# A change to a kernel

A Trainium2 kernel in raw Bass. Each change is traced through the code before it is run; then its result is given, and at the end why.

## The inputs

From the reference program:

~~~python
kernel_name = 'mk_seq_preln_d1_jaxref_r8_7dd5a8'
~~~

The reference program's inputs, by name, type and shape:

~~~text
L0_attn_x: float32 [8, 512, 128]
L0_attn_A: float32 [128, 128]
L0_attn_B: float32 [128, 128]
L0_attn_C: float32 [128, 128]
L0_attn_gamma: float32 [128]
L0_attn_beta: float32 [128]
L0_ffn_Wqkv: float32 [6, 128, 3072]
L0_ffn_q_scale: float32 [6, 64]
L0_ffn_k_scale: float32 [6, 64]
L0_ffn_Wo: float32 [6, 1024, 128]
L0_ffn_ln_g: float32 [6, 128]
L0_ffn_ln_b: float32 [6, 128]
L0_ffn_W1: float32 [6, 128, 682]
L0_ffn_b1: float32 [6, 682]
L0_ffn_W2: float32 [6, 341, 128]
L0_ffn_b2: float32 [6, 128]
~~~

## The kernel

This version passes the check below.

~~~python
from contextlib import ExitStack
import numpy as np
import concourse.bass as bass
from concourse import mybir
ALU = mybir.AluOpType
ACT = mybir.ActivationFunctionType
AX_X = mybir.AxisListType.X
F32 = mybir.dt.float32
BF16 = mybir.dt.bfloat16
I32 = mybir.dt.int32
P = 128
BATCH, SEQ, D = 8, 512, 128
DEPTH, HEADS, DH, WIN = 6, 16, 64, 32
INNER = HEADS * DH
FF = int(D * 4 * 2 / 3)
FT = [(0, 128), (128, 128), (256, FF - 256)]
NW = SEQ // WIN
FW = 64
NC = SEQ // FW
CH = BATCH * FW
GB = P // WIN
NG = BATCH // GB
HP = HEADS // 2
ROUND = 4
TILES = NC * ROUND
TB = CH // P
EPS = 1e-5
MASKED = -1e30
MAGIC = 0x5F3759DF
NEWTON = 3
NSTEPS = 2 + 3 * NEWTON
SCALE = 8.0
TURNS = DEPTH * NC
NT = TURNS * ROUND
def rsqrt(eng, x, bits, half, y, sem, base):
    eng.tensor_scalar(bits, x.bitcast(I32), 1, None, ALU.logical_shift_right).then_inc(sem, 1)
    eng.wait_ge(sem, base + 1)
    eng.tensor_scalar(y.bitcast(I32), bits, -1, MAGIC, ALU.mult, ALU.add).then_inc(sem, 1)
    n = 2
    for _ in range(NEWTON):
        eng.wait_ge(sem, base + n)
        eng.tensor_tensor(half, y, y, ALU.mult).then_inc(sem, 1)
        eng.wait_ge(sem, base + n + 1)
        eng.scalar_tensor_tensor(out=half, in0=half, scalar=-0.5, in1=x, op0=ALU.mult, op1=ALU.mult).then_inc(sem, 1)
        eng.wait_ge(sem, base + n + 2)
        eng.scalar_tensor_tensor(out=y, in0=half, scalar=1.5, in1=y, op0=ALU.add, op1=ALU.mult).then_inc(sem, 1)
        n += 3
class Steps:
    def __init__(self, eng, sem, base):
        self.eng, self.sem, self.base, self.n = eng, sem, base, 0
    def __call__(self, ins):
        ins.then_inc(self.sem, 1)
        self.n += 1
        self.eng.wait_ge(self.sem, self.base + self.n)
def layernorm(eng, step, src, dst, c, t4, bits):
    shape = [P, TB, D]
    mean, var, half, r = (t4[:, i, :] for i in range(4))
    step(eng.tensor_reduce(mean, src, AX_X, ALU.add))
    step(eng.tensor_scalar(mean, mean, 1.0 / D, None, ALU.mult))
    step(eng.tensor_tensor(dst, src, mean.unsqueeze(2).to_broadcast(shape), ALU.subtract))
    step(eng.tensor_tensor(c, dst, dst, ALU.mult))
    step(eng.tensor_reduce(var, c, AX_X, ALU.add))
    step(eng.tensor_scalar(var, var, 1.0 / D, EPS, ALU.mult, ALU.add))
    rsqrt(eng, var, bits, half, r, step.sem, step.base + step.n)
    step.n += NSTEPS
    eng.wait_ge(step.sem, step.base + step.n)
    step(eng.tensor_tensor(dst, dst, r.unsqueeze(2).to_broadcast(shape), ALU.mult))
LN_STEPS = 7 + NSTEPS
POST_STEPS = 1 + LN_STEPS + 3 + LN_STEPS
KEEP = 512
AT_OUTPUT, AT_INPUT, AT_XN = 3, 38, 54
DMA_W1 = 1 + 2 * len(FT)
DMA_W2 = len(FT) + 1
def build(nc, a):
    with ExitStack() as ctx:
        def sb(name, shape, dt=F32):
            return ctx.enter_context(nc.sbuf_tensor(name, shape, dt))
        def sem(name):
            return ctx.enter_context(nc.semaphore(name))
        ident = sb("ident", [P, P])
        ident_bf = sb("ident_bf", [P, P], BF16)
        mask = sb("mask", [P, NW * DH], BF16)
        x1 = sb("x1", [P, NC, TB, D])
        xa = sb("xa", [P, BATCH, 1 + SEQ])
        xb = sb("xb", [P, BATCH, 1 + SEQ])
        w_qk = sb("w_qk", [P, 2, 2, INNER])
        w_v = sb("w_v", [P, HP, D])
        w_o = sb("w_o", [P, HP, D])
        w_vo = sb("w_vo", [P, 2, HP, D])
        w_1 = sb("w_1", [P, 2 * FF])
        w_2 = sb("w_2", [P, 3, D])
        tab = sb("tab", [P, 2, 4, DH])
        qks = sb("qks", [P, 2, 4, DH])
        vec = sb("vec", [P, 9])
        xs = sb("xs", [P, ROUND, P])
        cosp = sb("cosp", [P, 2, 2, INNER])
        sinp = sb("sinp", [P, 2, INNER])
        sq = sb("sq", [P, 2, INNER])
        ss = sb("ss", [P, 2 * HEADS + TB])
        rbits = sb("rbits", [P, 2 * HEADS + TB], I32)
        rhalf = sb("rhalf", [P, 2 * HEADS + TB])
        rr = sb("rr", [P, 2, 2 * HEADS + TB])
        qT = sb("qT", [P, HP, P])
        kT = sb("kT", [P, NG, HP, GB, 2 * WIN])
        sh = sb("sh", [P, INNER])
        ex = sb("ex", [P, INNER])
        pn = sb("pn", [P, INNER])
        pT = sb("pT", [P, INNER])
        mx = sb("mx", [P, HEADS])
        esum = sb("esum", [P, HEADS])
        rsum = sb("rsum", [P, HEADS])
        xtm = sb("xtm", [P, NG, 2, D])
        px = sb("px", [P, HEADS, P])
        xc = sb("xc", [P, CH])
        xe = sb("xe", [P, CH])
        xr = sb("xr", [P, TB, D])
        xn = sb("xn", [P, TB, D])
        xf = sb("xf", [P, CH])
        stat = sb("stat", [P, TB, 6])
        aggr = sb("aggr", [P, TB, 2])
        shift = sb("shift", [P, TB])
        ge = sb("ge", [P, 3, CH])
        hh = sb("hh", [P, 3, CH])
        mask_f = ex
        flat = cosp.rearrange("p a c n -> p (a c n)")
        xn_tm = flat[:, 0:2 * CH].rearrange("p (r j d) -> p r j d", r=2, j=TB)
        xn_fm = flat[:, 2 * CH:4 * CH].rearrange("p (r n) -> p r n", r=2)
        hb = flat[:, 4 * CH:6 * CH].rearrange("p (r t b) -> p r t b", r=2, b=BATCH)
        lnc = sq[:, 0, 0:CH].rearrange("p (j d) -> p j d", j=TB)
        lno = sq[:, 1, 0:CH].rearrange("p (j d) -> p j d", j=TB)
        lnd = sinp[:, 0, 0:CH].rearrange("p (j d) -> p j d", j=TB)
        hs = px.rearrange("p h n -> p (h n)")[:, 0:CH]
        abc = qT[:, 0:3, :]
        abcT = qT[:, 3:6, :]
        gam = sh[:, 0:D]
        bet = sh[:, D:2 * D]
        t4 = sb("t4", [P, 4, TB])
        b4 = sb("b4", [P, TB], I32)
        fin = w_v.rearrange("p (r j) d -> p r j d", r=2)
        ps = ctx.enter_context(nc.psum_tensor("ps", [P, 8, 512], F32))
        R = ps[:, 0:2, :]
        S = ps[:, 2:4, :].rearrange("p a (h k) -> p (a h) k", k=DH)
        S0 = ps[:, 2, 0:P]
        S1 = ps[:, 3, 0:P]
        G = lambda k: ps[:, 4 + k, :]
        consts_in = sem("consts_in")
        abc_in = sem("abc_in")
        x_in = [sem(f"x_in{c}") for c in range(NC)]
        zeroed = sem("zeroed")
        tables_ready = sem("tables_ready")
        abc_turned = sem("abc_turned")
        abc_out = sem("abc_out")
        ln1_step = sem("ln1_step")
        ln1_turned = sem("ln1_turned")
        xn_out = sem("xn_out")
        pre_started = sem("pre_started")
        pre_done = sem("pre_done")
        h_done = sem("h_done")
        hs_done = sem("hs_done")
        hs_turned = sem("hs_turned")
        post_step = sem("post_step")
        post_turned = sem("post_turned")
        wq_in = sem("wq_in")
        wk_in = sem("wk_in")
        wv_in = sem("wv_in")
        wo_in = sem("wo_in")
        ln_in = sem("ln_in")
        w1_in = sem("w1_in")
        w2_in = sem("w2_in")
        tab_in = [sem(f"tab_in{i}") for i in range(2)]
        tab_ready = [sem(f"tab_ready{i}") for i in range(2)]
        xs_ready = sem("xs_ready")
        q_done = sem("q_done")
        k_done = sem("k_done")
        q_roped = sem("q_roped")
        k_roped = sem("k_roped")
        sq_done = sem("sq_done")
        ssq_done = sem("ssq_done")
        norm_step = sem("norm_step")
        rot_added = sem("rot_added")
        rot_ready = sem("rot_ready")
        turned = sem("turned")
        turn_evac = sem("turn_evac")
        sims_done = sem("sims_done")
        max_done = sem("max_done")
        centered = sem("centered")
        exp_done = sem("exp_done")
        esum_done = sem("esum_done")
        recip_done = sem("recip_done")
        weighed = sem("weighed")
        p_turned = sem("p_turned")
        xt_done = sem("xt_done")
        xt_evac = sem("xt_evac")
        px_done = sem("px_done")
        px_evac = sem("px_evac")
        vo_done = sem("vo_done")
        vo_evac = sem("vo_evac")
        y_done = sem("y_done")
        y_added = sem("y_added")
        xc_ready = sem("xc_ready")
        rows_done = sem("rows_done")
        rows_evac = sem("rows_evac")
        stat_step = sem("stat_step")
        shift_done = sem("shift_done")
        xn_ready = sem("xn_ready")
        cols_done = sem("cols_done")
        affine_done = sem("affine_done")
        gate_done = sem("gate_done")
        gelu_done = sem("gelu_done")
        a_done = sem("a_done")
        glu_done = sem("glu_done")
        fy_done = sem("fy_done")
        x_updated = sem("x_updated")
        end_read = sem("end_read")
        end_turned = sem("end_turned")
        end_added = sem("end_added")
        out_done = [sem(f"out_done{i}") for i in range(2)]
        block = ctx.enter_context(nc.Block())
        def tile(n):
            return 0 <= n < NT
        def turn_of(s, lag):
            T = (s - lag) // ROUND
            return T if (s - lag) % ROUND == 0 and 0 <= T < TURNS else None
        def layer_of(s):
            L = (s - 2) // TILES
            return L if (s - 2) % TILES == 0 and 0 <= L < DEPTH else None
        def leaving(s):
            c = (s - 4 * (TURNS - NC) - 15) // ROUND
            return c if s % ROUND == 3 and 0 <= c < NC - 1 else None
        FIRST_OUT = TURNS - NC + 4
        Q_BANKS, K_BANKS = (1, 2), (3, 0)
        TURN_ORDER = Q_BANKS + K_BANKS
        GATE_BANKS = (1, 2, 0)
        VALUES = ((11, 0, 2), (12, 1, 1), (12, 2, 2))
        LAST = 4 * (TURNS - 1) + 14
        normed = lambda s: min(s, NT) * (NSTEPS + 1)
        window = lambda n: n // ROUND % NC * 2 + n % ROUND // 2
        batches = lambda n: slice(GB * (n % NG), GB * (n % NG) + GB)
        tile_cols = lambda n: slice(1 + WIN * window(n), 1 + WIN * window(n) + WIN)
        tile_cols_before = lambda n: slice(WIN * window(n), WIN * window(n) + WIN)
        turn_cols = lambda T: slice(1 + FW * (T % NC), 1 + FW * (T % NC) + FW)
        turn_cols_before = lambda T: slice(FW * (T % NC), FW * (T % NC) + FW)
        def after(eng, signal, value):
            if value > 0:
                eng.wait_ge(signal, value)
        @block.sync
        def _(eng):
            for name, dst in (("ident", ident[:, :]), ("mask", mask_f[:, :])):
                eng.dma_start(dst, a[name]).then_inc(consts_in, 16)
            for i, name in enumerate("ABC"):
                eng.dma_start(abc[:, i, :], a["L0_attn_" + name]).then_inc(abc_in, 16)
            for name, dst in (("L0_attn_gamma", gam), ("L0_attn_beta", bet)):
                eng.dma_start(dst, a[name].rearrange("(o d) -> o d", o=1).to_broadcast([P, D])).then_inc(abc_in, 16)
            for c in range(NC):
                for r in range(2):
                    eng.dma_start(x1[FW * r:FW * r + FW, c, :, :],
                                  a["L0_attn_x"].rearrange("(g r) (c t) d -> r c t g d", r=2, t=FW)[r, c]).then_inc(x_in[c], 16)
            def load_qk(L):
                if L >= 2:
                    eng.wait_ge(k_done, TILES * (L - 1))
                for i, signal in enumerate((wq_in, wk_in)):
                    eng.dma_start(w_qk[:, L % 2, i, :], a["L0_ffn_Wqkv"][L, :, INNER * i:INNER * i + INNER]).then_inc(signal, 16)
            def load_vo(L):
                if L:
                    eng.wait_ge(vo_done, 4 * L)
                eng.dma_start(w_v[:, :, :], a["wv_t"][L].rearrange("(k p) n -> p k n", p=P)).then_inc(wv_in, 16)
                eng.dma_start(w_o[:, :, :], a["L0_ffn_Wo"][L].rearrange("(k p) n -> p k n", p=P)).then_inc(wo_in, 16)
            def load_ln(L):
                after(eng, affine_done, NC * L)
                for i, name in enumerate(("ln_g", "ln_b")):
                    eng.dma_start(vec[:, i:i + 1], a["L0_ffn_" + name][L:L + 1, :].rearrange("o p -> p o")).then_inc(ln_in, 16)
            def load_1(L):
                after(eng, glu_done, 3 * NC * L)
                eng.dma_start(w_1[:, :], a["L0_ffn_W1"][L]).then_inc(w1_in, 16)
                for u in range(2):
                    for m, (f0, fn) in enumerate(FT):
                        eng.dma_start(vec[0:fn, 3 + 3 * u + m:4 + 3 * u + m],
                                      a["L0_ffn_b1"][L:L + 1, u * FF + f0:u * FF + f0 + fn].rearrange("o p -> p o")).then_inc(w1_in, 16)
            def load_2(L):
                if L:
                    eng.wait_ge(x_updated, NC + NC * L)
                for m, (f0, fn) in enumerate(FT):
                    eng.dma_start(w_2[0:fn, m, :], a["L0_ffn_W2"][L, f0:f0 + fn, :]).then_inc(w2_in, 16)
                eng.dma_start(vec[:, 2:3], a["L0_ffn_b2"][L:L + 1, :].rearrange("o p -> p o")).then_inc(w2_in, 16)
            def load_table(w, T):
                if T:
                    eng.wait_ge(k_roped, 2 * (ROUND * (T - 1) + 2 * w + 2))
                eng.dma_start(tab[:, w, :, :].rearrange("p i d -> p (i d)"), a["tab"][T % NC * 2 + w]).then_inc(tab_in[w], 16)
                eng.dma_start(qks[:, w, :, :].rearrange("p i d -> p (i d)"),
                              a["scales"][T // NC:T // NC + 1, :].to_broadcast([P, 4 * DH])).then_inc(tab_in[w], 16)
            load_table(0, 0)
            load_table(1, 0)
            load_qk(0)
            load_vo(0)
            load_ln(0)
            load_1(0)
            load_2(0)
            def store(c):
                eng.wait_ge(end_added, c + 1)
                for r in range(2):
                    eng.dma_start(a["out"].rearrange("(g r) (c t) d -> r c t g d", r=2, t=FW)[r, c],
                                  fin[FW * r:FW * r + FW, c % 2, :, :]).then_inc(out_done[c % 2], 16)
            for T in range(TURNS):
                L = T // NC
                if T >= FIRST_OUT:
                    store(T - FIRST_OUT)
                if T + 1 < TURNS:
                    load_table(0, T + 1)
                if L and T % NC == 1:
                    load_ln(L)
                if T + 1 < TURNS:
                    load_table(1, T + 1)
                if L and T % NC == 1:
                    load_1(L)
                    load_2(L)
                if L + 1 < DEPTH and T % NC == 3:
                    load_qk(L + 1)
                    load_vo(L + 1)
            for c in range(TURNS - FIRST_OUT, NC):
                store(c)
            eng.wait_ge(out_done[0], 16 * NC)
            eng.wait_ge(out_done[1], 16 * NC)
        @block.gpsimd
        def _(eng):
            eng.memset(xa[:, :, 0:1], 0.0).then_inc(zeroed, 1)
            eng.memset(xb[:, :, 0:1], 0.0).then_inc(zeroed, 1)
            eng.memset(hb[:, 1, FW - 1, :], 0.0).then_inc(zeroed, 1)
            eng.memset(kT[:, :, :, :, :], 0.0).then_inc(zeroed, 1)
            eng.memset(xtm[:, :, :, :], 0.0).then_inc(zeroed, 1)
            for c in range(NC):
                eng.wait_ge(h_done, FW * c + FW)
                after(eng, hs_turned, c)
                eng.tensor_copy(hs.rearrange("p (b t) -> p b t", b=BATCH), hb[:, c % 2, :, :].rearrange("p t b -> p b t")).then_inc(hs_done, 1)
            def scale_table(w, T):
                eng.wait_ge(tab_in[w], 32 * (T + 1))
                eng.tensor_tensor(tab[:, w, :, :], tab[:, w, :, :], qks[:, w, :, :], ALU.mult).then_inc(tab_ready[w], 1)
            scale_table(0, 0)
            def step(s):
                A, B, C = s, s - 1, s - 2
                if tile(B):
                    eng.wait_ge(norm_step, normed(B + 1))
                    for i in range(2):
                        eng.wait_ge(rot_added, 2 * B + i + 1)
                        v = cosp[:, B % 2, i, :].rearrange("p (h d) -> p h d", d=DH)
                        eng.tensor_tensor(v, v, rr[:, B % 2, HEADS * i:HEADS * i + HEADS].unsqueeze(2).to_broadcast([P, HEADS, DH]),
                                          ALU.mult).then_inc(rot_ready, 1)
                if tile(C):
                    eng.wait_ge(recip_done, C + 1)
                    after(eng, p_turned, C)
                    eng.tensor_tensor(pn[:, :].rearrange("p (h k) -> p h k", k=DH), ex[:, :].rearrange("p (h k) -> p h k", k=DH),
                                      rsum[:, :].unsqueeze(2).to_broadcast([P, HEADS, DH]), ALU.mult).then_inc(weighed, 1)
                if tile(A):
                    for i, roped in enumerate((q_roped, k_roped)):
                        eng.wait_ge(roped, 2 * A + 2)
                        eng.tensor_tensor(cosp[:, A % 2, i, :], cosp[:, A % 2, i, :], sinp[:, i, :], ALU.add).then_inc(rot_added, 1)
                    if A % ROUND == 1:
                        scale_table(1, A // ROUND)
                    if A % ROUND == 3 and A + 1 < NT:
                        scale_table(0, A // ROUND + 1)
            for s in range(NT + 2):
                step(s)
        @block.tensor
        def _(eng):
            eng.wait_ge(abc_in, 16 * 5)
            eng.wait_ge(consts_in, 32)
            for i in range(3):
                eng.transpose(ps[:, 0, 128 * i:128 * i + 128], abc[:, i, :], ident[:, :]).then_inc(abc_turned, 1)
            def turn_xn(c):
                eng.wait_ge(ln1_step, LN_STEPS * (c + 1))
                after(eng, xn_out, c)
                for j in range(TB):
                    t = eng.transpose(ps[:, 3, P * j:P * j + P], xn_tm[:, c % 2, j, :], ident[:, :])
                t.then_inc(ln1_turned, 1)
            def outputs(c):
                eng.wait_ge(hs_done, c + 1)
                after(eng, post_step, POST_STEPS * c)
                for j in range(TB):
                    t = eng.matmul(ps[:, 4, P * j:P * j + P], hs[:, P * j:P * j + P], abcT[:, 2, :], start=True, stop=True)
                t.then_inc(hs_turned, 1)
            def turn_input(c):
                eng.wait_ge(post_step, POST_STEPS * (c + 1))
                after(eng, x_updated, c)
                for j in range(TB):
                    t = eng.transpose(ps[:, 5, P * j:P * j + P], lnd[:, j, :], ident[:, :])
                t.then_inc(post_turned, 1)
            def keep_warm():
                eng.matmul(ps[:, 7, 0:KEEP].rearrange("p (a n) -> p a n", n=P), ident_bf[:, :],
                           ident_bf[:, :].unsqueeze(1).to_broadcast([P, KEEP // P, P]), start=True, stop=True)
            turn_xn(0)
            eng.wait_ge(abc_out, 1)
            eng.wait_ge(zeroed, 5)
            eng.wait_ge(tables_ready, 2)
            for c in range(NC):
                r = c % 2
                after(eng, h_done, FW * c)
                eng.wait_ge(xn_out, c + 1)
                eng.matmul(ps[:, r, :], abcT[:, 1, :], xn_fm[:, r, :].rearrange("p (b t) -> p t b", b=BATCH),
                           start=True, stop=False, skip_group_check=True).then_inc(pre_started, 1)
                for t in range(FW):
                    after(eng, h_done, FW * c + t)
                    prev = hb[:, r, t - 1, :] if t else hb[:, 1 - r, FW - 1, :]
                    eng.matmul(ps[:, r, BATCH * t:BATCH * t + BATCH], abcT[:, 0, :], prev, start=False, stop=t == FW - 1,
                               skip_group_check=True).then_inc(pre_done, 1)
                    keep_warm()
                    keep_warm()
                    if t == AT_OUTPUT and c:
                        outputs(c - 1)
                    if t == AT_INPUT and c:
                        turn_input(c - 1)
                    if t == AT_XN and c < NC - 1:
                        turn_xn(c + 1)
            outputs(NC - 1)
            turn_input(NC - 1)
            def project(n, i):
                if n % TILES == 0:
                    eng.wait_ge((wq_in, wk_in)[i], 16 * (n // TILES + 1))
                for u in range(2):
                    t = eng.matmul(ps[:, u, :], xs[:, n % ROUND, :], w_qk[:, n // TILES % 2, i, 512 * u:512 * u + 512], start=True, stop=True)
                t.then_inc((q_done, k_done)[i], 1)
            def turn(n, i, banks):
                for u, k in enumerate(banks):
                    for m in range(4):
                        at = 512 * u + 128 * m
                        t = eng.transpose(G(k)[:, 128 * m:128 * m + 128], cosp[:, n % 2, i, at:at + 128], ident[:, :])
                    t.then_inc(turned, 1)
            def evacuated(s, k):
                if tile(s - 1):
                    eng.wait_ge(turn_evac, 4 * (s - 1) + TURN_ORDER.index(k) + 1)
            def ffn(s):
                T = turn_of(s, 7)
                if T is not None:
                    eng.wait_ge(xc_ready, 2 * (T + 1))
                    evacuated(s, 1)
                    for i in range(TB):
                        t = eng.transpose(G(1)[:, P * i:P * i + P], xc[:, P * i:P * i + P], ident[:, :])
                    t.then_inc(rows_done, 1)
                T = turn_of(s, 9)
                if T is not None:
                    eng.wait_ge(xn_ready, TB * (T + 1))
                    evacuated(s, 1)
                    for i in range(TB):
                        t = eng.transpose(G(1)[:, P * i:P * i + P], xn[:, i, :], ident[:, :])
                    t.then_inc(cols_done, 1)
                T = turn_of(s, 10)
                if T is not None:
                    eng.wait_ge(affine_done, T + 1)
                    eng.wait_ge(w1_in, 16 * DMA_W1 * (T // NC + 1))
                    for m, (f0, fn) in enumerate(FT):
                        evacuated(s, GATE_BANKS[m])
                        eng.matmul(G(GATE_BANKS[m])[0:fn], w_1[:, FF + f0:FF + f0 + fn], xf[:, :], start=True, stop=True).then_inc(gate_done, 1)
                for lag, m, k in VALUES:
                    T = turn_of(s, lag)
                    if T is not None:
                        eng.wait_ge(gelu_done, 3 * (T + 1))
                        evacuated(s, k)
                        f0, fn = FT[m]
                        eng.matmul(G(k)[0:fn], w_1[:, f0:f0 + fn], xf[:, :], start=True, stop=True).then_inc(a_done, 1)
                T = turn_of(s, 13)
                if T is not None:
                    eng.wait_ge(glu_done, 3 * (T + 1))
                    eng.wait_ge(w2_in, 16 * DMA_W2 * (T // NC + 1))
                    evacuated(s, 2)
                    for m, (f0, fn) in enumerate(FT):
                        t = eng.matmul(G(2), w_2[0:fn, m, :], hh[0:fn, m, :], start=m == 0, stop=m == 2)
                    t.then_inc(fy_done, 1)
            def ffn_left(s, k):
                T = turn_of(s, 7)
                if T is not None and k == 1:
                    eng.wait_ge(stat_step, (2 * TB + 1) * (T + 1))
                    eng.wait_ge(rows_evac, T + 1)
                T = turn_of(s, 9)
                if T is not None and k == 1:
                    eng.wait_ge(affine_done, T + 1)
                T = turn_of(s, 10)
                if T is not None and k in GATE_BANKS:
                    eng.wait_ge(gelu_done, 3 * T + GATE_BANKS.index(k) + 1)
                for lag, m, bank in VALUES:
                    T = turn_of(s, lag)
                    if T is not None and k == bank:
                        eng.wait_ge(glu_done, 3 * T + m + 1)
                T = turn_of(s, 13)
                if T is not None and k == 2:
                    eng.wait_ge(x_updated, NC + T + 1)
                c = leaving(s)
                if c is not None and k == 3:
                    eng.wait_ge(end_added, c + 1)
            def result(c):
                eng.wait_ge(end_read, c + 1)
                after(eng, end_added, c)
                for i in range(TB):
                    t = eng.transpose(G(3)[:, P * i:P * i + P], xe[:, P * i:P * i + P], ident[:, :])
                t.then_inc(end_turned, 1)
            def step(s):
                A, B, C, E = s, s - 1, s - 2, s - 3
                if tile(A):
                    eng.wait_ge(xs_ready, 2 * (A + 1))
                    after(eng, k_roped, 2 * A)
                    after(eng, sq_done, 2 * A)
                    project(A, 0)
                if tile(C):
                    eng.wait_ge(centered, C + 1)
                if tile(E):
                    eng.wait_ge(px_evac, 4 * (E + 1))
                    if E % TILES == 0:
                        eng.wait_ge(vo_evac, 4 * (E // TILES + 1))
                    after(eng, y_added, E)
                    for i in range(HEADS):
                        t = eng.matmul(S0, w_vo[:, i // HP, i % HP, :], px[:, i, :], start=i == 0, stop=i == HEADS - 1)
                    t.then_inc(y_done, 1)
                if tile(C):
                    after(eng, xt_evac, C)
                    eng.transpose(S1, xs[:, C % ROUND, :], ident[:, :]).then_inc(xt_done, 1)
                L = layer_of(s)
                if L is not None:
                    eng.wait_ge(wv_in, 16 * (L + 1))
                    eng.wait_ge(wo_in, 16 * (L + 1))
                    for i in range(HP):
                        for x in range(2):
                            t = eng.matmul(G(2 * x + i // 4)[:, D * (i % 4):D * (i % 4) + D], w_v[64 * x:64 * x + 64, i, :],
                                           w_o[64 * x:64 * x + 64, i, :], start=True, stop=True)
                            if i % 4 == 3:
                                t.then_inc(vo_done, 1)
                if tile(B):
                    if L is not None:
                        eng.wait_ge(vo_evac, 4 * (L + 1))
                    eng.wait_ge(rot_ready, 2 * B + 1)
                    turn(B, 0, Q_BANKS)
                if tile(A):
                    eng.wait_ge(q_roped, 2 * A + 2)
                    eng.wait_ge(sq_done, 2 * A + 1)
                    project(A, 1)
                if tile(B):
                    eng.wait_ge(rot_ready, 2 * B + 2)
                    turn(B, 1, K_BANKS)
                ffn(s)
                c = leaving(s)
                if c is not None:
                    if tile(B):
                        eng.wait_ge(turn_evac, 4 * B + 3)
                    result(c)
                if tile(B):
                    if tile(E):
                        eng.wait_ge(y_added, E + 1)
                    after(eng, xt_evac, B)
                    w = window(B)
                    for h2 in range(2):
                        eng.matmul(ps[:, 2 + h2, :].rearrange("p (h k) -> p h k", k=DH), ident_bf[:, :],
                                   mask[:, DH * w:DH * w + DH].unsqueeze(1).to_broadcast([P, HP, DH]), start=True, stop=False, skip_group_check=True)
                    eng.wait_ge(turn_evac, 4 * B + 4)
                    for hp in range(HP):
                        for h2 in range(2):
                            rows = slice(64 * h2, 64 * h2 + 64)
                            for b in range(GB):
                                t = eng.matmul(ps[32 * b:32 * b + 32, 2 + h2, DH * hp:DH * hp + DH], qT[rows, hp, 32 * b:32 * b + 32],
                                               kT[rows, B % NG, hp, b, :], start=False, stop=hp == HP - 1, skip_group_check=True)
                    t.then_inc(sims_done, 1)
                if tile(C):
                    eng.wait_ge(xt_evac, C + 1)
                    eng.wait_ge(p_turned, C + 1)
                    if not tile(B):
                        for k in range(4):
                            ffn_left(s, k)
                    for k in range(2):
                        for b in (3, 0, 1, 2):
                            if tile(B) and k == 0:
                                ffn_left(s, b)
                            rows = slice(32 * b, 32 * b + 32)
                            t = eng.matmul(G(b), xtm[rows, C % NG, k, :], pT[rows, :].rearrange("p (h k q) -> p h k q", k=2, q=WIN)[:, :, k, :],
                                           start=k == 0, stop=k == 1)
                            if k == 1:
                                t.then_inc(px_done, 1)
                else:
                    for k in range(4):
                        ffn_left(s, k)
            for s in range(LAST):
                step(s)
            result(NC - 1)
        @block.scalar
        def _(eng):
            eng.wait_ge(abc_turned, 3)
            eng.copy(abcT.rearrange("p a n -> p (a n)"), ps[:, 0, 0:384]).then_inc(abc_out, 1)
            def take_xn(c):
                eng.wait_ge(ln1_turned, c + 1)
                after(eng, pre_started, c - 1)
                eng.copy(xn_fm[:, c % 2, :], ps[:, 3, :]).then_inc(xn_out, 1)
            def take_input(c):
                eng.wait_ge(post_turned, c + 1)
                eng.copy(xa[:, :, turn_cols(c)], ps[:, 5, :].rearrange("p (b t) -> p b t", b=BATCH)).then_inc(x_updated, 1)
            take_xn(0)
            for c in range(NC):
                after(eng, hs_done, c - 1)
                for t in range(FW):
                    eng.wait_ge(pre_done, FW * c + t + 1)
                    eng.activation(hb[:, c % 2, t, :], ps[:, c % 2, BATCH * t:BATCH * t + BATCH], ACT.Tanh).then_inc(h_done, 1)
                    if t == AT_INPUT and c:
                        take_input(c - 1)
                    if t == AT_XN and c < NC - 1:
                        take_xn(c + 1)
            take_input(NC - 1)
            def shifted(dst, src, which, cols, before, signal):
                for h, at in enumerate((cols, before)):
                    rows = slice(64 * h, 64 * h + 64)
                    eng.copy(dst[rows], src[rows, which, at]).then_inc(signal, 1)
            def tile_input(n):
                after(eng, xt_done, n - 3)
                if n % ROUND == 0:
                    eng.wait_ge(x_updated, n // ROUND + 1)
                shifted(xs[:, n % ROUND, :].rearrange("p (b t) -> p b t", b=GB), xa, batches(n), tile_cols(n), tile_cols_before(n), xs_ready)
            def square(n, i):
                eng.wait_ge((q_roped, k_roped)[i], 2 * n + 2)
                after(eng, ssq_done, 2 * n - 1 + i)
                eng.activation(sq[:, i, :], R.rearrange("p a n -> p (a n)"), ACT.Square).then_inc(sq_done, 1)
            def ffn(s):
                T = turn_of(s, 7)
                if T is not None:
                    eng.wait_ge(stat_step, (2 * TB + 1) * T + TB)
                    after(eng, xn_ready, TB * T)
                    eng.copy(xr[:, :, :].rearrange("p j d -> p (j d)"), G(1)).then_inc(rows_evac, 1)
                T = turn_of(s, 8)
                if T is not None:
                    eng.wait_ge(shift_done, T + 1)
                    eng.wait_ge(rows_evac, T + 1)
                    after(eng, cols_done, T)
                    for i in range(TB):
                        at = 2 * HEADS + i
                        eng.activation(xn[:, i, :], xr[:, i, :], ACT.Identity, bias=shift[:, i:i + 1], scale=rr[:, 1, at:at + 1]).then_inc(xn_ready, 1)
                T = turn_of(s, 9)
                if T is not None:
                    eng.wait_ge(ln_in, 32 * (T // NC + 1))
                    eng.wait_ge(cols_done, T + 1)
                    after(eng, a_done, 3 * T)
                    eng.activation(xf[:, :], G(1), ACT.Identity, bias=vec[:, 1:2], scale=vec[:, 0:1]).then_inc(affine_done, 1)
                T = turn_of(s, 10)
                if T is not None:
                    gelu(T, 1)
                    gelu(T, 2)
            def gelu(T, m):
                f0, fn = FT[m]
                eng.wait_ge(w1_in, 16 * DMA_W1 * (T // NC + 1))
                after(eng, glu_done, 3 * T)
                eng.wait_ge(gate_done, 3 * T + m + 1)
                eng.activation(ge[0:fn, m, :], G(GATE_BANKS[m])[0:fn], ACT.Gelu, bias=vec[0:fn, 6 + m:7 + m]).then_inc(gelu_done, 1)
            def step(s):
                A, B, C, E = s, s - 1, s - 2, s - 3
                if tile(E):
                    after(eng, y_done, E)
                    for i, b in enumerate((3, 0, 1, 2)):
                        eng.wait_ge(px_done, 4 * E + i + 1)
                        eng.copy(px[:, :, 32 * b:32 * b + 32], G(b).rearrange("p (h q) -> p h q", q=WIN)).then_inc(px_evac, 1)
                if tile(A + 1):
                    tile_input(A + 1)
                if tile(C):
                    eng.wait_ge(centered, C + 1)
                    after(eng, weighed, C)
                    eng.activation(ex[:, :], sh[:, :], ACT.Exp, scale=SCALE).then_inc(exp_done, 1)
                if tile(A):
                    square(A, 0)
                if tile(C):
                    eng.wait_ge(xt_done, C + 1)
                    eng.copy(xtm[:, C % NG, C % ROUND // 2, :], S1).then_inc(xt_evac, 1)
                L = layer_of(s)
                if L is not None:
                    for k in (0, 2, 1, 3):
                        eng.wait_ge(vo_done, 4 * L + (2 if k % 2 == 0 else 4))
                        eng.copy(w_vo[:, k // 2, 4 * (k % 2):4 * (k % 2) + 4, :].rearrange("p i d -> p (i d)"), G(k)).then_inc(vo_evac, 1)
                if tile(B):
                    after(eng, sims_done, B)
                    for u, k in enumerate(Q_BANKS):
                        eng.wait_ge(turned, 4 * B + u + 1)
                        eng.copy(qT[:, 4 * u:4 * u + 4, :].rearrange("p a n -> p (a n)"), G(k)).then_inc(turn_evac, 1)
                    slot = B % ROUND // 2
                    for u, k in enumerate(K_BANKS):
                        eng.wait_ge(turned, 4 * B + u + 3)
                        dst = kT[:, B % NG, 4 * u:4 * u + 4, :, 32 * slot:32 * slot + 32]
                        eng.copy(dst, G(k).rearrange("p (h b t) -> p h b t", h=4, b=GB)).then_inc(turn_evac, 1)
                T = turn_of(s, 10)
                if T is not None:
                    gelu(T, 0)
                if tile(A):
                    square(A, 1)
                ffn(s)
                T = turn_of(s, 6)
                if T is not None:
                    eng.wait_ge(y_added, ROUND * (T + 1))
                    after(eng, rows_done, T)
                    shifted(xc[:, :].rearrange("p (b t) -> p b t", b=BATCH), xb, slice(0, BATCH), turn_cols(T), turn_cols_before(T), xc_ready)
            def read_result(c):
                eng.wait_ge(x_updated, DEPTH * NC + c + 1)
                after(eng, end_turned, c)
                eng.copy(xe[:, :].rearrange("p (b t) -> p b t", b=BATCH), xa[:, :, 1 + FW * c:1 + FW * c + FW]).then_inc(end_read, 1)
            tile_input(0)
            for s in range(LAST):
                if leaving(s + 1) is not None:
                    read_result(leaving(s + 1))
                step(s)
            read_result(NC - 1)
        @block.vector
        def _(eng):
            eng.wait_ge(consts_in, 32)
            eng.tensor_copy(ident_bf[:, :], ident[:, :]).then_inc(tables_ready, 1)
            eng.tensor_copy(mask[:, :], mask_f[:, :]).then_inc(tables_ready, 1)
            def normalise(c):
                after(eng, ln1_turned, c - 1)
                step = Steps(eng, ln1_step, c * LN_STEPS)
                layernorm(eng, step, x1[:, c, :, :], xn_tm[:, c % 2, :, :], lnc, t4, b4[:, :])
                assert step.n == LN_STEPS
            def post(c):
                row = x1[:, c, :, :]
                eng.wait_ge(hs_turned, c + 1)
                after(eng, post_turned, c)
                step = Steps(eng, post_step, c * POST_STEPS)
                step(eng.tensor_tensor(lno, ps[:, 4, :].rearrange("p (j d) -> p j d", j=TB), xn_tm[:, c % 2, :, :], ALU.add))
                layernorm(eng, step, lno, lnd, lnc, t4, b4[:, :])
                step(eng.tensor_tensor(lnd, lnd, gam.unsqueeze(1).to_broadcast([P, TB, D]), ALU.mult))
                step(eng.tensor_tensor(lnd, lnd, bet.unsqueeze(1).to_broadcast([P, TB, D]), ALU.add))
                step(eng.tensor_tensor(row, row, lnd, ALU.add))
                layernorm(eng, step, row, lnd, lnc, t4, b4[:, :])
                assert step.n == POST_STEPS
            eng.wait_ge(x_in[0], 32)
            normalise(0)
            for c in range(1, NC):
                eng.wait_ge(x_in[c], 32)
            eng.wait_ge(abc_in, 16 * 5)
            for c in range(NC):
                if c:
                    post(c - 1)
                if c < NC - 1:
                    normalise(c + 1)
            post(NC - 1)
            def rope(n, i):
                roped = (q_roped, k_roped)[i]
                w = n % ROUND // 2
                src = R.rearrange("p a (h d) -> p (a h) d", d=DH)
                cos = tab[:, w, 2 * i, :].unsqueeze(1).to_broadcast([P, HEADS, DH])
                sin = tab[:, w, 2 * i + 1, :].rearrange("p (u f) -> p u f", u=2).unsqueeze(1).to_broadcast([P, HEADS, 2, 32])
                eng.wait_ge((q_done, k_done)[i], n + 1)
                after(eng, turned, 4 * (n - 2) + 2 + 2 * i)
                eng.tensor_tensor(cosp[:, n % 2, i, :].rearrange("p (h d) -> p h d", d=DH), src, cos, ALU.mult).then_inc(roped, 1)
                after(eng, rot_added, 2 * n - 1 + i)
                swapped = R.rearrange("p a (h u f) -> p (a h) u f", u=2, f=32)[:, :, ::-1, :]
                eng.tensor_tensor(sinp[:, i, :].rearrange("p (h u f) -> p h u f", u=2, f=32), swapped, sin, ALU.mult).then_inc(roped, 1)
            def square_sum(n, i):
                eng.wait_ge(sq_done, 2 * n + i + 1)
                if i == 0:
                    after(eng, norm_step, normed(n))
                eng.tensor_reduce(ss[:, HEADS * i:HEADS * i + HEADS], sq[:, i, :].rearrange("p (h d) -> p h d", d=DH),
                                  AX_X, ALU.add).then_inc(ssq_done, 1)
            def inverse_roots(s, lo, hi):
                base = normed(s)
                eng.tensor_scalar(ss[:, lo:hi], ss[:, lo:hi], 1e-24, None, ALU.max).then_inc(norm_step, 1)
                eng.wait_ge(norm_step, base + 1)
                rsqrt(eng, ss[:, lo:hi], rbits[:, lo:hi], rhalf[:, lo:hi], rr[:, s % 2, lo:hi], norm_step, base + 1)
            def glu(T, m, k):
                fn = FT[m][1]
                eng.wait_ge(w1_in, 16 * DMA_W1 * (T // NC + 1))
                eng.wait_ge(a_done, 3 * T + m + 1)
                eng.wait_ge(gelu_done, 3 * T + m + 1)
                after(eng, fy_done, T)
                eng.scalar_tensor_tensor(out=hh[0:fn, m, :], in0=G(k)[0:fn], scalar=vec[0:fn, 3 + m:4 + m], in1=ge[0:fn, m, :],
                                         op0=ALU.add, op1=ALU.mult).then_inc(glu_done, 1)
            def statistics(T):
                base = (2 * TB + 1) * T
                eng.wait_ge(rows_done, T + 1)
                after(eng, stat_step, base)
                for i in range(TB):
                    eng.bn_stats(stat[:, i, :], G(1)[:, P * i:P * i + P]).then_inc(stat_step, 1)
                after(eng, shift_done, T)
                for i in range(TB):
                    eng.wait_ge(stat_step, base + i + 1)
                    eng.bn_aggr(aggr[:, i, :], stat[:, i, :]).then_inc(stat_step, 1)
            def variance(T, s):
                eng.wait_ge(stat_step, (2 * TB + 1) * T + 2 * TB)
                after(eng, norm_step, normed(s))
                eng.tensor_scalar(ss[:, 2 * HEADS:], aggr[:, :, 1], EPS, None, ALU.add).then_inc(stat_step, 1)
            def mean_shift(T, s):
                eng.wait_ge(norm_step, normed(s) if s <= NT else normed(s) + NSTEPS + 1)
                after(eng, xn_ready, TB * T)
                eng.scalar_tensor_tensor(out=shift[:, :], in0=aggr[:, :, 0], scalar=-1.0, in1=rr[:, 1, 2 * HEADS:],
                                         op0=ALU.mult, op1=ALU.mult).then_inc(shift_done, 1)
            def update(T):
                eng.wait_ge(w2_in, 16 * DMA_W2 * (T // NC + 1))
                eng.wait_ge(fy_done, T + 1)
                cols = turn_cols(T)
                eng.scalar_tensor_tensor(out=xa[:, :, cols], in0=G(2).rearrange("p (b t) -> p b t", b=BATCH),
                                         scalar=vec[:, 2:3], in1=xb[:, :, cols], op0=ALU.add, op1=ALU.add).then_inc(x_updated, 1)
            def result(c):
                eng.wait_ge(end_turned, c + 1)
                eng.wait_ge(vo_done, 4 * DEPTH)
                if c >= 2:
                    eng.wait_ge(out_done[c % 2], 32 * (c // 2))
                eng.tensor_tensor(fin[:, c % 2, :, :], G(3).rearrange("p (j d) -> p j d", j=TB), x1[:, c, :, :], ALU.add).then_inc(end_added, 1)
            def step(s):
                A, B, C, E = s, s - 1, s - 2, s - 3
                if tile(A):
                    if A % 2 == 0:
                        eng.wait_ge(tab_ready[A % ROUND // 2], A // ROUND + 1)
                    rope(A, 0)
                T = turn_of(s, 8)
                if T is not None:
                    mean_shift(T, s)
                if tile(C):
                    eng.wait_ge(exp_done, C + 1)
                    after(eng, recip_done, C)
                    eng.tensor_reduce(esum[:, :], ex[:, :].rearrange("p (h k) -> p h k", k=DH), AX_X, ALU.add).then_inc(esum_done, 1)
                    eng.wait_ge(esum_done, C + 1)
                    after(eng, weighed, C)
                    eng.reciprocal(rsum[:, :], esum[:, :]).then_inc(recip_done, 1)
                if tile(A):
                    square_sum(A, 0)
                if tile(E):
                    eng.wait_ge(y_done, E + 1)
                    eng.tensor_tensor(xb[:, batches(E), tile_cols(E)], S0.rearrange("p (b t) -> p b t", b=GB),
                                      xa[:, batches(E), tile_cols(E)], ALU.add).then_inc(y_added, 1)
                if tile(A):
                    rope(A, 1)
                if tile(C):
                    eng.wait_ge(weighed, C + 1)
                    after(eng, px_done, 4 * C)
                    eng.transpose(pT[:, :], pn[:, :]).then_inc(p_turned, 1)
                T7, T11, T12, T13 = turn_of(s, 7), turn_of(s, 11), turn_of(s, 12), turn_of(s, 13)
                if T7 is not None:
                    statistics(T7)
                if T11 is not None:
                    glu(T11, 0, 2)
                if T12 is not None:
                    glu(T12, 1, 1)
                if T13 is not None:
                    update(T13)
                c = leaving(s)
                if c is not None:
                    result(c)
                if tile(A):
                    square_sum(A, 1)
                if tile(B):
                    eng.wait_ge(sims_done, B + 1)
                    eng.tensor_reduce(mx[:, :], S, AX_X, ALU.max).then_inc(max_done, 1)
                if T12 is not None:
                    glu(T12, 2, 2)
                if T7 is not None:
                    variance(T7, s)
                if tile(B):
                    eng.wait_ge(max_done, B + 1)
                    after(eng, exp_done, B)
                    eng.tensor_tensor(sh[:, :].rearrange("p (h k) -> p h k", k=DH), S, mx[:, :].unsqueeze(2).to_broadcast([P, HEADS, DH]),
                                      ALU.subtract).then_inc(centered, 1)
                if tile(A):
                    eng.wait_ge(ssq_done, 2 * A + 2)
                    after(eng, rot_ready, 2 * (A - 1))
                    if T7 is not None:
                        eng.wait_ge(stat_step, (2 * TB + 1) * (T7 + 1))
                    inverse_roots(s, 0, 2 * HEADS + (TB if T7 is not None else 0))
                elif T7 is not None:
                    eng.wait_ge(stat_step, (2 * TB + 1) * (T7 + 1))
                    inverse_roots(s, 2 * HEADS, 2 * HEADS + TB)
            for s in range(LAST):
                step(s)
            result(NC - 1)
def rotary_tables():
    half = np.arange(0, DH, 2, dtype=np.float32)
    inv = (np.float32(1.0) / np.float32(10000.0) ** (half / np.float32(DH))).astype(np.float32)
    t = np.arange(SEQ, dtype=np.float32)
    f = t[:, None] * inv[None, :]
    f = np.concatenate([f, f], -1)
    base = (half + np.float32(0.4 * DH)) / np.float32(1.4 * DH)
    power = (t - SEQ // 2) / np.float32(WIN // 2)
    sc = (base[None, :] ** power[:, None]).astype(np.float32)
    sc = np.concatenate([sc, sc], -1)
    sign = np.where(np.arange(DH) < DH // 2, -1.0, 1.0).astype(np.float32)
    c, s = np.cos(f), np.sin(f) * sign
    inv_sc = np.float32(1.0) / sc
    full = np.stack([c * sc, s * sc, c * inv_sc, s * inv_sc]).astype(np.float32)
    tile = full.reshape(4, NW, WIN, DH).transpose(1, 2, 0, 3).reshape(NW, WIN, 4 * DH)
    return np.ascontiguousarray(np.tile(tile, (1, GB, 1)))
def mask_table():
    q = np.arange(WIN)[:, None]
    k = np.arange(WIN)[None, :]
    own = np.where(k <= q, 0.0, MASKED)
    before = np.where(k >= q, 0.0, MASKED)
    none = np.full((WIN, WIN), MASKED)
    m = np.concatenate([np.concatenate((own, before if w else none) if w % 2 == 0 else (before, own), 1) for w in range(NW)], 1)
    return np.ascontiguousarray(np.tile(m, (GB, 1)).astype(np.float32))
def scale_rows(q, k):
    def swap(v):
        return np.concatenate((v[:, DH // 2:], v[:, :DH // 2]), 1)
    rows = np.concatenate((q, swap(q), k, swap(k)), 1)
    return np.ascontiguousarray(np.concatenate((rows, rows[-1:]), 0))
_INS = ["L0_attn_x", "L0_attn_A", "L0_attn_B", "L0_attn_C", "L0_attn_gamma", "L0_attn_beta", "L0_ffn_Wqkv",
        "L0_ffn_Wo", "L0_ffn_ln_g", "L0_ffn_ln_b", "L0_ffn_W1", "L0_ffn_b1", "L0_ffn_W2", "L0_ffn_b2"]
def kernel(**inputs):
    import concourse.bacc as bacc
    from concourse.bass_utils import run_bass_kernel_spmd
    nc = bacc.Bacc("TRN2", target_bir_lowering=False, num_devices=1)
    arrays, aps = {}, {}
    data = {n: np.ascontiguousarray(inputs[n]) for n in _INS}
    data.update(scales=scale_rows(np.asarray(inputs["L0_ffn_q_scale"]), np.asarray(inputs["L0_ffn_k_scale"])))
    data.update(wv_t=np.ascontiguousarray(np.asarray(inputs["L0_ffn_Wqkv"])[:, :, 2 * INNER:].transpose(0, 2, 1)))
    data.update(tab=rotary_tables(), mask=mask_table(), ident=np.eye(P, dtype=np.float32))
    for name, v in data.items():
        arrays["in_" + name] = v
        aps[name] = nc.dram_tensor("in_" + name, v.shape, mybir.dt.from_np(v.dtype), kind="ExternalInput").ap()
    aps["out"] = nc.dram_tensor("out_0", (BATCH, SEQ, D), F32, kind="ExternalOutput").ap()
    build(nc, aps)
    r = run_bass_kernel_spmd(nc, [arrays], core_ids=[0])
    return r.results[0]["out_0"]
~~~

## The check

Each version is built for the chip and then run in the instruction-level simulator with its race detector on. The run must end, and the outputs must be finite and agree with the reference within bounds. A version can fail by a data race, a semaphore race, a deadlock, NaN or inf, wrong values, a read of memory that it has not written, or a refusal by the build. The simulator fills memory that was never written with NaN and refuses most reads of bytes that still belong to an earlier tile.

## Change 1, to the kernel above

~~~diff
--- before.py
+++ after.py
@@ -201,6 +201,7 @@
         rows_done = sem("rows_done")
         rows_evac = sem("rows_evac")
         stat_step = sem("stat_step")
+        variance_done = sem("variance_done")
         shift_done = sem("shift_done")
         xn_ready = sem("xn_ready")
         cols_done = sem("cols_done")
@@ -337,6 +338,12 @@
             scale_table(0, 0)
             def step(s):
                 A, B, C = s, s - 1, s - 2
+                T = turn_of(s, 8)
+                if T is not None:
+                    eng.wait_ge(norm_step, normed(s) if s <= NT else normed(s) + NSTEPS + 1)
+                    after(eng, xn_ready, TB * T)
+                    eng.scalar_tensor_tensor(out=shift[:, :], in0=aggr[:, :, 0], scalar=-1.0, in1=rr[:, 1, 2 * HEADS:],
+                                             op0=ALU.mult, op1=ALU.mult).then_inc(shift_done, 1)
                 if tile(B):
                     eng.wait_ge(norm_step, normed(B + 1))
                     for i in range(2):
@@ -357,7 +364,12 @@
                         scale_table(1, A // ROUND)
                     if A % ROUND == 3 and A + 1 < NT:
                         scale_table(0, A // ROUND + 1)
-            for s in range(NT + 2):
+                T = turn_of(s, 7)
+                if T is not None:
+                    eng.wait_ge(stat_step, 2 * TB * T + 2 * TB)
+                    after(eng, norm_step, normed(s))
+                    eng.tensor_scalar(ss[:, 2 * HEADS:], aggr[:, :, 1], EPS, None, ALU.add).then_inc(variance_done, 1)
+            for s in range(LAST):
                 step(s)
         @block.tensor
         def _(eng):
@@ -466,7 +478,6 @@
             def ffn_left(s, k):
                 T = turn_of(s, 7)
                 if T is not None and k == 1:
-                    eng.wait_ge(stat_step, (2 * TB + 1) * (T + 1))
                     eng.wait_ge(rows_evac, T + 1)
                 T = turn_of(s, 9)
                 if T is not None and k == 1:
@@ -613,7 +624,7 @@
             def ffn(s):
                 T = turn_of(s, 7)
                 if T is not None:
-                    eng.wait_ge(stat_step, (2 * TB + 1) * T + TB)
+                    eng.wait_ge(stat_step, 2 * TB * T + TB)
                     after(eng, xn_ready, TB * T)
                     eng.copy(xr[:, :, :].rearrange("p j d -> p (j d)"), G(1)).then_inc(rows_evac, 1)
                 T = turn_of(s, 8)
@@ -759,7 +770,7 @@
                 eng.scalar_tensor_tensor(out=hh[0:fn, m, :], in0=G(k)[0:fn], scalar=vec[0:fn, 3 + m:4 + m], in1=ge[0:fn, m, :],
                                          op0=ALU.add, op1=ALU.mult).then_inc(glu_done, 1)
             def statistics(T):
-                base = (2 * TB + 1) * T
+                base = 2 * TB * T
                 eng.wait_ge(rows_done, T + 1)
                 after(eng, stat_step, base)
                 for i in range(TB):
@@ -768,15 +779,6 @@
                 for i in range(TB):
                     eng.wait_ge(stat_step, base + i + 1)
                     eng.bn_aggr(aggr[:, i, :], stat[:, i, :]).then_inc(stat_step, 1)
-            def variance(T, s):
-                eng.wait_ge(stat_step, (2 * TB + 1) * T + 2 * TB)
-                after(eng, norm_step, normed(s))
-                eng.tensor_scalar(ss[:, 2 * HEADS:], aggr[:, :, 1], EPS, None, ALU.add).then_inc(stat_step, 1)
-            def mean_shift(T, s):
-                eng.wait_ge(norm_step, normed(s) if s <= NT else normed(s) + NSTEPS + 1)
-                after(eng, xn_ready, TB * T)
-                eng.scalar_tensor_tensor(out=shift[:, :], in0=aggr[:, :, 0], scalar=-1.0, in1=rr[:, 1, 2 * HEADS:],
-                                         op0=ALU.mult, op1=ALU.mult).then_inc(shift_done, 1)
             def update(T):
                 eng.wait_ge(w2_in, 16 * DMA_W2 * (T // NC + 1))
                 eng.wait_ge(fy_done, T + 1)
@@ -795,9 +797,6 @@
                     if A % 2 == 0:
                         eng.wait_ge(tab_ready[A % ROUND // 2], A // ROUND + 1)
                     rope(A, 0)
-                T = turn_of(s, 8)
-                if T is not None:
-                    mean_shift(T, s)
                 if tile(C):
                     eng.wait_ge(exp_done, C + 1)
                     after(eng, recip_done, C)
@@ -836,8 +835,6 @@
                     eng.tensor_reduce(mx[:, :], S, AX_X, ALU.max).then_inc(max_done, 1)
                 if T12 is not None:
                     glu(T12, 2, 2)
-                if T7 is not None:
-                    variance(T7, s)
                 if tile(B):
                     eng.wait_ge(max_done, B + 1)
                     after(eng, exp_done, B)
@@ -847,10 +844,10 @@
                     eng.wait_ge(ssq_done, 2 * A + 2)
                     after(eng, rot_ready, 2 * (A - 1))
                     if T7 is not None:
-                        eng.wait_ge(stat_step, (2 * TB + 1) * (T7 + 1))
+                        eng.wait_ge(variance_done, T7 + 1)
                     inverse_roots(s, 0, 2 * HEADS + (TB if T7 is not None else 0))
                 elif T7 is not None:
-                    eng.wait_ge(stat_step, (2 * TB + 1) * (T7 + 1))
+                    eng.wait_ge(variance_done, T7 + 1)
                     inverse_roots(s, 2 * HEADS, 2 * HEADS + TB)
             for s in range(LAST):
                 step(s)
~~~

### Trace

1. Hunks in order.
 - New semaphore `variance_done`.
 - GpSimd `step` opens with the old `mean_shift`: reads `aggr[:, :, 0]` and `rr[:, 1, 32:]`, writes `shift`, increments `shift_done`.
 - GpSimd `step` closes with the old `variance`: reads `aggr[:, :, 1]`, writes `ss[:, 32:]`, increments `variance_done`. Its loop grows from `NT + 2` to `LAST`.
 - Tensor `ffn_left` drops its `stat_step` wait for bank k=1.
 - Scalar `ffn` waits for `2 * TB * T + TB`.
 - `statistics` base becomes `2 * TB * T`.
 - Vector loses both functions and their calls. `inverse_roots` is guarded by `variance_done, T7 + 1`.

2. Constants: TB = 512/128 = 4, NSTEPS = 11, `normed(s)` = 12·min(s,192), NT = 192, TURNS = 48, LAST = 4·47+14 = 202. `stat_step` now gets 4 bn_stats and 4 bn_aggr, 8 per turn.

3. Does every `stat_step` threshold match 8 per turn? T=0: base 0, Scalar waits 4, GpSimd waits 8. T=1: Vector waits 8, Scalar 12, GpSimd 16. T=47: base 376, Scalar 380, GpSimd 384. `wait_ge(stat_step, base + i + 1)` for aggr i names bn_stats i. No `2 * TB + 1` factor remains: both guards of `inverse_roots` went to `variance_done` and the Tensor use was deleted. The counts agree.

4. Does the deleted Tensor wait leave bank 5 (G(1)) open? Its step-7 readers are Vector's bn_stats and Scalar's copy into `xr`. Tensor then overwrites it with the px matmul, after `eng.wait_ge(rows_evac, T + 1)`. The Scalar copy started only after `stat_step >= 8T+4`, so all four bn_stats had completed. `rows_evac` therefore covers both readers, and bn_aggr touches no PSUM. That wait was redundant for the bank, and the two readers still never share it in time.

5. `ss[:, 32:36]`: who used it before the GpSimd write? At s=7 the earlier `inverse_roots` calls covered 0:32 only. At s=11 the call of s=7 is finished once `norm_step >= 132`, which `after(eng, norm_step, normed(s))` demands. Vector's `square_sum` in the same step writes 0:32, disjoint bytes. Vector's read follows `wait_ge(variance_done, T7 + 1)`, and GpSimd increments that on completion. Both directions are ordered.

6. `aggr`: GpSimd reads it after `stat_step >= 8T+8`, when all four aggregates are in. The next overwrite is `statistics(T+1)` at s=11, after `after(eng, shift_done, T)` with value 1, so the shift read is over. The variance read is over too, because Vector passed `variance_done >= 1` in step 7. Nothing is left unordered.

7. `rr[:, 1, 32:]`: 7+4T is odd, so `inverse_roots(s)` writes half 1. At s=8 GpSimd waits `norm_step >= 96`, the full count after step 7, hence the last Newton write. The next write of these four columns is s=11, after `shift_done`. Scalar also reads them as `scale`. Its read at s=8 ends before `xn_ready`, which Tensor waits for at s=9 before issuing `rows_done` at s=11, and Vector waits for that `rows_done` in `statistics`. Scalar learns that `rr` is complete through `shift_done`, whose producer waited on `norm_step`. The chain holds.

8. `shift`: the write at s=12 waits `xn_ready >= 4`, all four activations of turn 0; the first read waits `shift_done >= 1`. No byte is read before it is written.

9. Did Vector lose an ordering it needed from the removed `norm_step` waits? For s < 192, `square_sum(n, 0)` waits `normed(n)`, before any new use of `ss`, `rbits` or `rhalf`. At s=195 there is no `square_sum`. The `elif` waits `variance_done >= 48`, and GpSimd raised that only after `norm_step >= 2304`. The old final step, s=191, is thereby complete before new increments begin. For s=196, `normed(s) + NSTEPS + 1` = 2316, exactly after the s=195 call. No other engine increments `norm_step`.

10. Can GpSimd deadlock at the end of step 7? It waits for `statistics(0)` on Vector, which stands after `rope(7, 1)` and the pT transpose. Those need `q_done`, `k_done`, `rot_added` up to 14 (from step 6), and `weighed >= 6` (GpSimd step 7, already issued). `rows_done` needs Tensor's `ffn(7)`, behind the turns of B=6, which need `rot_ready` 14, produced at the head of GpSimd step 7. `evacuated(7, 1)` needs Scalar's `turn_evac`, placed before Scalar's `ffn`. None of these needs GpSimd step 8.

11. GpSimd step 8 begins with `norm_step >= 96`. The very next block (B=7) already had that wait, so no new dependence arises. In the other direction, Vector's `inverse_roots(7)` waits for the end of GpSimd step 7, whose waits on Vector's step 7 are `recip_done`, `q_roped`, `k_roped` and `stat_step`, all earlier there.

12. Do the table DMAs now close a loop, since `scale_table(0, T+1)` stands before variance? Middle trip s=43: `scale_table(0, 11)` needs the load in Sync iteration 10, behind `load_2(1)` waiting `x_updated >= 16`, update T=7, at s=41. It is also behind `load_1(1)` waiting for glu of T=7, at s=40. Neither needs variance of T=9. At s=179, `store(0)` stands before table 45 and waits `end_added >= 1` from s=175. `scale_table(1, 10)` at s=41 needs `affine_done >= 8`, from s=37, and `k_roped >= 80`, from s=39. No cycle appears.

13. Loop bound: variance for T=47 falls at s=195 and shift at s=196, both below 202. `NT + 2` = 194 would have missed them. For s ≥ 194 the tile guards are false and the scale calls sit inside `if tile(A)`. All 48 turns are served.

14. Operand legality: all operands are fp32 SBUF tensors of [128, 4] with an immediate scalar, and no PSUM is named, which the Trainium skill's "PSUM — Partial Sum Buffer" forbids to GpSimd. Neither new op reads what a neighbouring GpSimd op wrote, so the eight cores' lack of a mutual barrier does not bite. Whether GpSimd takes `scalar_tensor_tensor` the Trainium skill does not say outright. This remains the one open risk. The arithmetic is unchanged fp32 add and multiply.

15. Weighing: counts, buffers and progress all close. The riskiest new access is GpSimd's write of `ss[:, 32:]` against Vector's `inverse_roots`, closed by `eng.wait_ge(variance_done, T7 + 1)` and `after(eng, norm_step, normed(s))`. The forecast is a pass, with a build refusal of the GpSimd instruction as the residual doubt.

Verdict before the run: it passes the check (chance of passing: 84 in 100).

### Result

The version was refused by the build.

~~~text
ValueError: I-641: Engine Pool is invalid for TensorScalarPtr instruction. Must be DVE. A scalar_tensor_tensor runs only on the Vector engine (DVE), and the compiler refuses the program. Use nc.vector.scalar_tensor_tensor
  line 899, in kernel: build(nc, aps)
  line 324, in build: @block.gpsimd
  line 373, in _: step(s)
  line 345, in step: eng.scalar_tensor_tensor(out=shift[:, :], in0=aggr[:, :, 0], scalar=-1.0, in1=rr[:, 1, 2 * HEADS:],
~~~

## Trying a fix

Trace step 14 left this open, and the build settles it: it refuses I-641, the `scalar_tensor_tensor` on Pool, at the `shift` write of `@block.gpsimd`. GpSimd must form minus mean times `rr` with accepted instructions: a `tensor_scalar`, then a `tensor_tensor`, with a semaphore wait between them. No other GpSimd line uses it.

~~~diff
--- before.py
+++ after.py
@@ -203,4 +203,5 @@
         stat_step = sem("stat_step")
         variance_done = sem("variance_done")
+        mean_negated = sem("mean_negated")
         shift_done = sem("shift_done")
         xn_ready = sem("xn_ready")
@@ -343,6 +344,7 @@
                     eng.wait_ge(norm_step, normed(s) if s <= NT else normed(s) + NSTEPS + 1)
                     after(eng, xn_ready, TB * T)
-                    eng.scalar_tensor_tensor(out=shift[:, :], in0=aggr[:, :, 0], scalar=-1.0, in1=rr[:, 1, 2 * HEADS:],
-                                             op0=ALU.mult, op1=ALU.mult).then_inc(shift_done, 1)
+                    eng.tensor_scalar(shift[:, :], aggr[:, :, 0], -1.0, None, ALU.mult).then_inc(mean_negated, 1)
+                    eng.wait_ge(mean_negated, T + 1)
+                    eng.tensor_tensor(shift[:, :], shift[:, :], rr[:, 1, 2 * HEADS:], ALU.mult).then_inc(shift_done, 1)
                 if tile(B):
                     eng.wait_ge(norm_step, normed(B + 1))
~~~

The build had already emitted GpSimd's `tensor_scalar` at step 7 before it stopped at step 8, and the kernel multiplies with `tensor_tensor` there. `mean_negated` orders the second instruction's read of `shift`; `xn_ready` guards the first write. `shift_done` still rises once per turn and now follows both reads of `aggr` and `rr`. Negating first keeps the arithmetic. The moved work's waits have never run, so a hidden race or deadlock is the remaining, smaller risk. Chance of passing: 91 in 100.

The patched version passed the check.

The run confirms that the build takes both replacement instructions and that the moved work ends with right values and no race; the patched version was not run on a chip. The patch cures the fault and keeps both moved pieces on GpSimd. It gives up the single instruction: each turn now has one more GpSimd instruction and wait. Returning only the `shift` write to Vector would also remove the refused instruction from GpSimd, but take back half of the move; that version was not run.

## Why change 1 failed

The rule is one of engine and instruction form: `scalar_tensor_tensor` exists only on Vector, and the build enforces this whatever the operands, counts and waits are. It comes from the compiler's refusal. Before the change the line stood in `mean_shift`, called from the body under `@block.vector`, so the form and its engine agreed. Splitting it leaves the value unchanged, because multiplying by -1.0 is exact.

On a chip. The build refuses this version, so no program exists and nothing reaches a chip.

The trace in hindsight. Step 14 fell short. It reached the right line and left open whether GpSimd takes `scalar_tensor_tensor`, then kept the doubt as residual behind a pass. It had checked dtype, memory and neighbours, but had not settled whether the engine has the instruction.

The printed code gave a strong hint. In the passing kernel every `scalar_tensor_tensor`, in `rsqrt`, `glu`, `mean_shift` and `update`, is issued from the Vector block. The GpSimd block holds only `memset`, `tensor_copy` and `tensor_tensor`, besides its waits. That pattern alone proves nothing, since `tensor_scalar` was also new there and the patched version builds with it. It did show that this form had no precedent on the engine.

Step 15 then ranked the access to `ss[:, 32:]`, already closed, as the riskiest new access, and left the open point second. The main counts hold on recounting: 8 increments of `stat_step` a turn, 2304 and 2316 for `norm_step`, last turns at s=195 and s=196.

To carry over. When a change moves an instruction from the Vector block to the GpSimd block, check for each moved instruction form that GpSimd has it, apart from its operands and waits. A `scalar_tensor_tensor` is accepted only on Vector, while the `tensor_scalar` and `tensor_tensor` forms used in the repair build on GpSimd.
